# A change to a kernel

A Trainium2 kernel in raw Bass. Each change is traced through the code before it is run; then its result is given, and at the end why.

## The inputs

From the reference program:

~~~python
kernel_name = 'mk_seq_preln_d2_jaxref_r8_48b223'
~~~

The reference program's inputs, by name, type and shape:

~~~text
L0_attn_x: float32 [32, 256, 128]
L0_attn_Wq: float32 [128, 128]
L0_attn_Wk: float32 [128, 128]
L0_attn_Wv: float32 [128, 128]
L0_attn_Wu: float32 [128, 128]
L0_ffn_w1: float32 [128, 512]
L0_ffn_b1: float32 [512]
L0_ffn_w2: float32 [512, 128]
L0_ffn_b2: float32 [128]
L1_attn_wq: float32 [128, 128]
L1_attn_wk: float32 [128, 128]
L1_attn_wv: float32 [128, 128]
L1_attn_wo: float32 [128, 128]
L1_ffn_wqkv: float32 [2, 128, 1536]
L1_ffn_q_scale: float32 [2, 64]
L1_ffn_k_scale: float32 [2, 64]
L1_ffn_wo: float32 [2, 512, 128]
L1_ffn_ln_g: float32 [2, 128]
L1_ffn_ln_b: float32 [2, 128]
L1_ffn_w1: float32 [2, 128, 682]
L1_ffn_b1: float32 [2, 682]
L1_ffn_w2: float32 [2, 341, 128]
L1_ffn_b2: float32 [2, 128]
~~~

## The kernel

This version passes the check below. Parts that the changes do not touch are left out, as marked.

~~~python
import numpy as np
from contextlib import ExitStack
import concourse.bass as bass
from concourse import mybir
BATCH, SEQ, DIM = 32, 256, 128
STREAMS = 6
P = 128
TT = SEQ // P
H16, HD8 = 16, 8
GROUPS = H16 // 4
FF0 = 512
HEADS, HD, INNER = 8, 64, 512
PAIRS = HEADS // 2
WINDOW = 64
LAYERS = 2
KEPT_X, KEPT_Y = 6, 4
HID = int(DIM * 4 * 2 / 3)
HTILES = [(0, 128), (128, 128), (256, HID - 256)]
EPS = 1e-5
NEG = -1e30
SCALE0 = 1.0 / float(np.sqrt(DIM))
SCALE1 = 1.0 / float(np.sqrt(HD8))
def shape_constants():
    f = np.float32
    tri = np.where(np.arange(P)[None, :] > np.arange(P)[:, None], f(NEG), f(0)).astype(f)
    i1 = P + np.arange(P)[:, None]
    j1 = WINDOW + np.arange(SEQ - WINDOW)[None, :]
    band = np.where((i1 < j1) | (i1 > j1 + WINDOW), f(NEG), f(0)).astype(f)
    masks = np.concatenate([tri, band], axis=1)
    t = np.arange(SEQ, dtype=f)
    freq1 = (f(1) / f(10000.0) ** (np.arange(0, HD8, 2, dtype=f) / f(HD8))).astype(f)
    ang1 = np.outer(t, freq1).astype(f)
    cos1 = np.repeat(np.cos(ang1), 2, axis=1)
    sin1 = np.stack([-np.sin(ang1), np.sin(ang1)], axis=-1).reshape(SEQ, HD8)
    rope1 = np.concatenate([cos1, sin1], axis=1).astype(f)
    half = np.arange(0, HD, 2, dtype=f)
    freq2 = (f(1) / f(10000.0) ** (half / f(HD))).astype(f)
    ang2 = (t[:, None] * freq2[None, :]).astype(f)
    base = (half + f(0.4 * HD)) / f(1.4 * HD)
    power = (t - SEQ // 2) / f(WINDOW // 2)
    scale = (base[None, :] ** power[:, None]).astype(f)
    cos2, sin2 = np.cos(ang2).astype(f), np.sin(ang2).astype(f)
    qk_scale = f(8.0)
    def table(c, s):
        return np.concatenate([c, c, -s, s], axis=1)
    rope2 = np.concatenate([table(cos2 * scale * qk_scale, sin2 * scale * qk_scale),
                            table(cos2 / scale, sin2 / scale)], axis=1).astype(f)
    return {"c_ident": np.eye(P, dtype=f), "c_masks": masks, "c_rope1": rope1, "c_rope2": rope2}
ATTN0, ATTN1, LOCAL0, LOCAL1, FEED0, FEED1 = range(STREAMS)
ROUNDS = 26
FIRST = {
    "tensor": (
        "0000000000000000000000000000000000000000000000111100000010000111010011000000100000011100001001100111"
        "1000101111002222111112221001022202222220111100112222222220000100202111000002222220000102202221101102"
        "1121000110110022111112222210144442220222221111010140442002222224132220000333003332023330003333300222"
        "2221110000210202220211011200110333333333130113113002222333333111110013333312222223011110311444402222"
        "2444002222222242255551353335000050020250001233"
    ),
    "scalar": (
        "0000000000000000000000000000000000000000001110000000010010000111100000000000000011111100001111111000"
        "0000011110022111111222221001002222222211112222222220000000200220000111111002222220000122222111111000"
        "0000111102220021111112222214444122200111122222004442222222322200000003330033322000033300333332222221"
        "1111100001222221111000000110333333333301111332220022211111133333300133333122222211110044444222224442"
# ... lines 64 to 87 left out
TURNS = {
# ... lines 89 to 109 left out
LAST = {
# ... lines 111 to 151 left out
FIRST_BANKS = (
# ... lines 153 to 159 left out
BANKS = (
# ... lines 161 to 163 left out
LAST_BANKS = (
# ... lines 165 to 170 left out
STEADY_FILLERS = {(ATTN0, "scores", 1): (3, 0), (ATTN0, "maxes", 1): (3, 1), (ATTN1, "scores", 0): (3, 0), (LOCAL0, "qkv2", 0): (2, 0)}
END_FILLERS = {
# ... lines 173 to 177 left out
NBANKS = 8
class Unit:
    def __init__(self, kind, part=0, source=None, **counts):
        self.kind, self.part, self.source = kind, part, source
        self.uses = counts.pop("bank", 0)
        self.raises = counts
        self.at, self.buffers = {}, []
def norm_units(source):
    return [Unit("stats", source=source, bn_done=2, moments=2, var_eps=1, rstd=1),
            Unit("apply", source=source, **({"passed_on": 1} if source == "z" else {"normed": 1}))]
# ... lines 188 to 196 left out
    def scores(g):
        return Unit("scores", g, bank=4, **(dict(masked=4) if rotary else {}))
    def mix(g):
        return Unit("mix", g, bank=1)
# ... lines 201 to 206 left out
    def qkv(n):
        return Unit("qkv2", n, bank=1, **(dict(sq_ready=1, sums=1, raw_ready=1) if n % 3 < 2 else {}))
    def cosine(u):
        return Unit("cos2", u, cos_part=1)
    def add(u):
        return Unit("add2", u, rot_sum=1)
    def norms(t):
        return Unit("norms2", t, ss_ready=1, rn_ready=1)
    def scale(u):
        return Unit("scale2", u, rope_ready=1)
# ... lines 217 to 222 left out
    def turn_p(u):
        return Unit("turn_p", u, bank=1)
    def mix2(u):
        return Unit("mix2", u, bank=1)
# ... lines 227 to 229 left out
def feed_units(last):
    units = [Unit("shift_rows", rows_in=2 * 16, rows_left=1)] + norm_units("h")
    units += [Unit("turn", source="gained", bank=1)]
    units += [Unit("up2", c, bank=1, gelu_done=1) for c in range(len(HTILES))]
    units += [Unit("down2", bank=1, plus_bias=1)]
    if last:
        units += [Unit("finish", out_ready=1)]
    return units
# ... lines 238 to 254 left out
def max_part(k, part):
    if k == ATTN1 and part == 0:
        return 0, 0, GROUPS
    n = part + 1 if k == ATTN1 else part
    return n // 2, 2 * (n % 2), 2
def plan():
# ... lines 261 to 264 left out
    def order(engine):
        queues = [iter([u for units in sequences for (stream, n), u in units.items() if stream == k]) for k in range(STREAMS)]
        return [next(queues[int(k)]) for k in FIRST[engine] + ROUNDS * TURNS[engine] + LAST[engine]]
    orders = {engine: order(engine) for engine in TURNS}
    banks, count = iter(FIRST_BANKS + ROUNDS * BANKS + LAST_BANKS), {}
    for u in orders["tensor"]:
        u.at = dict(count)
        u.buffers = []
        for i in range(u.uses):
            b = int(next(banks))
            count["bank", b] = count.get(("bank", b), 0) + 1
# ... lines 276 to 279 left out
def fused_block(nc, x, wqkv0, w1_0, b1_0, w2_0, b2_0, wqkv1, wo1, wqkv2, q_scale, k_scale, wo2,
                ln_g, ln_b, w1_2, b1_2, w2_2, b2_2, c_ident, c_masks, c_rope1, c_rope2, out):
    f32, f32r = mybir.dt.float32, mybir.dt.float32r
    ALU, ACT, AX = mybir.AluOpType, mybir.ActivationFunctionType, mybir.AxisListType
    x_rows = x.rearrange("b (t p) d -> b p t d", p=P)
    out_rows = out.rearrange("b (t p) d -> b p t d", p=P)
    with ExitStack() as ctx:
        def sb(name, shape, dt=f32):
            return ctx.enter_context(nc.sbuf_tensor(name, shape, dt))
        def pb(name, shape):
            return ctx.enter_context(nc.psum_tensor(name, shape, f32))
        def sem(name):
            return ctx.enter_context(nc.semaphore(name))
        ident_r = sb("ident_r", [P, P], f32r)
        ident = ident_r[:].bitcast(f32)
        masks = sb("masks", [P, P + SEQ - WINDOW], f32r)
        causal = masks[:, 0:P]
        band1 = masks[:, P:P + SEQ - WINDOW]
        band0 = masks[:, P + WINDOW:2 * P + WINDOW]
        wqkv_sb = sb("wqkv_sb", [P, 2, 3 * DIM])
        wo1_sb = sb("wo1_sb", [P, DIM])
        w1_0_sb = sb("w1_0_sb", [P, FF0])
        b1_0_sb = sb("b1_0_sb", [P, FF0 // P])
        w2_0_sb = sb("w2_0_sb", [P, FF0 // P, DIM])
        b2_0_sb = sb("b2_0_sb", [P, DIM])
        wqkv2_sb = sb("wqkv2_sb", [P, LAYERS, 3 * INNER])
        wo2_sb = sb("wo2_sb", [P, LAYERS, INNER // P, DIM])
        w1_2_sb = sb("w1_2_sb", [P, LAYERS, 2 * HID])
        b1_2_sb = sb("b1_2_sb", [P, LAYERS, 2, 3])
        w2_2_sb = sb("w2_2_sb", [P, LAYERS, 3, DIM])
        b2_2_sb = sb("b2_2_sb", [P, LAYERS, DIM])
        lng_sb = sb("lng_sb", [P, LAYERS])
        lnb_sb = sb("lnb_sb", [P, LAYERS])
        rope1_sb = sb("rope1_sb", [P, TT, 2, HD8])
        minus_half = sb("minus_half", [P, 2 * HEADS])
        eps_tile = sb("eps_tile", [P, TT])
        rope2_sb = sb("rope2_sb", [P, LAYERS, TT, 2, 2, HD])
        xin = sb("xin", [P, TT, DIM])
        xout = sb("xout", [P, TT, DIM])
        XB = sb("XB", [P, KEPT_X, TT, DIM])
        YB = sb("YB", [P, KEPT_Y, TT, DIM])
# ... lines 321 to 326 left out
        QB = sb("QB", [P, 2, TT, H16, 32])
        KB = sb("KB", [P, 2, TT, H16, 32])
        qT = sb("qT", [P, 2, GROUPS, SEQ], f32r)
        kT = sb("kT", [P, 2, GROUPS, SEQ], f32r)
        V = sb("V", [P, 2, TT, H16, 16])
# ... lines 332 to 339 left out
        hS = sb("hS", [P, 2, SEQ + 1])
        rawA = sb("rawA", [P, 2, 1024])
        rawB = sb("rawB", [P, 2, 1024])
        V2 = sb("V2", [P, 2, TT, INNER])
        rawQ = sb("rawQ", [P, 2, PAIRS * SEQ])
        qT2 = rawQ[:, :, :].rearrange("p l (c q) -> p l c q", c=PAIRS)
        kT2 = sb("kT2", [P, 2, PAIRS, SEQ])
        rawP = sb("rawP", [P, 2, HEADS * P])
# ... lines 348 to 352 left out
        rn = sb("rn", [P, 2, TT, 2, HEADS])
        q2 = rawA[:, :, 0:1024].rearrange("p l (t n) -> p l t n", t=TT)
        k2 = rawB[:, :, :].rearrange("p l (t n) -> p l t n", t=TT)
        probs2 = [[raw[:, l, 0:640].rearrange("p (e n) -> p e n", e=2) for raw in (rawA, rawQ)] for l in range(LAYERS)]
        o2T = rawB[:, :, :].rearrange("p l (c q) -> p l c q", c=PAIRS)
        feed_h = sb("feed_h", [P, 2, TT, DIM])
        feed_hT = sb("feed_hT", [P, 2, SEQ])
        up2T = sb("up2T", [P, 2, len(HTILES), SEQ])
        two_in_P0 = rawP[:, :, :].rearrange("p l (u n) -> p l u n", u=2)
        sines = [rawQ[:, :, :].rearrange("p l (u n) -> p l u n", u=2), two_in_P0]
        squares = [P1[:, :, :, WINDOW * (m + 1):WINDOW * (m + 2)] for m in range(2)]
        h = [probs_in[:, n:n + TT * DIM].rearrange("p (t d) -> p t d", t=TT) for n in (1024, 3072)]\
            + [None, None] + [feed_h[:, l] for l in range(LAYERS)]
        hT = [probs_in[:, n:n + SEQ] for n in (0, 2048)] + [None, None] + [feed_hT[:, l] for l in range(LAYERS)]
        X0 = probs_in[:, 2 * SEQ:2 * SEQ + TT * DIM].rearrange("p (t d) -> p t d", t=TT)
        att = h
        biased = h
        ident_in = rawC[:, 0, 0:P]
        masks_in = rawA[:, 0, 0:P + SEQ - WINDOW]
        scales_in = rawB[:, 0, 0:2 * LAYERS * HD].rearrange("p (m l d) -> p m l d", m=2, l=LAYERS)
        rope2_in = rawB[:, 1, 0:TT * 4 * HD].rearrange("p (t m c d) -> p t m c d", t=TT, m=2, c=2)
        psum = [pb(f"bank{b}", [P, 512]) for b in range(NBANKS)]
        orders, sequences = plan()
        rises = {}
        for u in sequences[0].values():
            for name, n in u.raises.items():
                rises[name, u.stream] = rises.get((name, u.stream), 0) + n
        raised = {(name, k): sem(f"{name}_{k}") for (name, k), n in rises.items() if n}
        full = [sem(f"bank{b}_full") for b in range(NBANKS)]
        emptied = [sem(f"bank{b}_emptied") for b in range(NBANKS)]
        EARLY, REST = 0, 1
        loaded = [sem("loaded_early"), sem("loaded_rest")]
        N_LOADS = [0, 0]
        x_loaded, stored = sem("x_loaded"), sem("stored")
        setup_pool, setup_act, setup_dve = sem("setup_pool"), sem("setup_act"), sem("setup_dve")
        paced = sem("paced")
        staged = sem("staged")
        def sig(name, u):
            return raised[name, u.stream]
        def so_far(name, u):
            return u.at.get((name, u.stream), 0)
        def of_sequence(name, k, u, behind=0):
            return rises[name, k] * (u.sequence + 1 - behind)
        def fellow(u, k, kind, part=None):
            return [v for (stream, n), v in sequences[u.sequence].items()
                    if stream == k and v.kind == kind and (part is None or v.part == part)][-1]
        def taken_by_last(u, kind):
            if u.sequence == 0:
                return []
            return taken([v for (stream, n), v in sequences[u.sequence - 1].items() if stream == u.stream and v.kind == kind][-1])
        def earlier(u, kind, part=None):
            mine = [v for (stream, n), v in sequences[u.sequence].items()
                    if stream == u.stream and n < u.number and v.kind == kind and (part is None or v.part == part)]
            return max(mine, key=lambda v: v.number)
        def free(u):
            return [(("bank", b), count) for b, count in u.buffers]
        def taken(u):
            return [(("bank", b), count + 1) for b, count in u.buffers]
        def newest(*groups):
            counts = [c for group in groups for c in group]
            return [(emptied[c[1]], max(n for b, n in counts if b == c)) for c in dict(counts)]
        def uses(u, n=0):
            return u.buffers[n][1]
        def tile(u, n=0):
            return psum[u.buffers[n][0]]
        def has_emptied(u, n=0):
            return emptied[u.buffers[n][0]]
        def has_filled(u, n=0):
            return full[u.buffers[n][0]]
        def x_of(u):
            return XB[:, u.sequence % KEPT_X]
        def y_of(u):
            return YB[:, u.sequence % KEPT_Y]
        def run(engine, unit, rest=None):
            waited = rest is None
            for u in orders[engine]:
                if not waited and (u.stream != ATTN0 or u.sequence > 0):
                    rest()
                    waited = True
                unit(u)
        block = ctx.enter_context(nc.Block())
        @block.sync
        def _(sp):
            def load(dst, src, p=REST):
                sp.dma_start(dst, src).then_inc(loaded[p], 16)
                N_LOADS[p] += 1
            sp.sem_inc(stored, 16)
            sp.dma_start(xin[:], x_rows[0]).then_inc(x_loaded, 16)
            load(ident_in, c_ident, EARLY)
            load(masks_in, c_masks, EARLY)
            load(wqkv_sb[:, 0], wqkv0, EARLY)
            load(w1_0_sb[:], w1_0, EARLY)
            load(b1_0_sb[:], b1_0, EARLY)
            load(w2_0_sb[:], w2_0.rearrange("(c p) d -> p c d", p=P), EARLY)
            load(b2_0_sb[:], b2_0.partition_broadcast(P), EARLY)
            load(wqkv_sb[:, 1], wqkv1)
            load(wo1_sb[:], wo1)
            load(rope1_sb[:], c_rope1.rearrange("(t p) (c d) -> p t c d", p=P, c=2))
            load(rope2_in, c_rope2.rearrange("(t p) (m c d) -> p t m c d", p=P, m=2, c=2))
            load(wqkv2_sb[:], wqkv2.rearrange("l k n -> k l n"))
            load(lng_sb[:], ln_g)
            load(lnb_sb[:], ln_b)
            load(b1_2_sb[:], b1_2)
            load(w1_2_sb[:], w1_2.rearrange("l k n -> k l n"))
            for l in range(LAYERS):
                load(scales_in[:, 0, l, :], q_scale[l].partition_broadcast(P))
                load(scales_in[:, 1, l, :], k_scale[l].partition_broadcast(P))
                load(b2_2_sb[:, l, :], b2_2[l].partition_broadcast(P))
                load(wo2_sb[:, l], wo2[l].rearrange("(c p) d -> p c d", p=P))
                for c, (at, n) in enumerate(HTILES):
                    load(w2_2_sb[0:n, l, c, :], w2_2[l, at:at + n, :])
            def unit(u):
                k, l = u.stream, (u.stream - LOCAL0) % LAYERS
                if u.kind == "residual" and u.sequence + 1 < BATCH:
                    sp.wait_ge(sig("resid", u), so_far("resid", u) + 1)
                    sp.sem_inc(paced, 1)
                    sp.dma_start(xin[:], x_rows[u.sequence + 1]).then_inc(x_loaded, 16)
                elif u.kind == "shift_rows":
                    for sem, count in newest(taken(fellow(u, LOCAL0 + l, "project2")), taken_by_last(u, "down2")):
                        sp.wait_ge(sem, count)
                    sp.sem_inc(paced, 1)
                    sp.dma_start(h[k][0:1, 1, 64:DIM], y_of(u)[P - 1:P, 0, 64:DIM]).then_inc(sig("rows_in", u), 16)
                    sp.dma_start(h[k][1:P, :, 64:DIM], y_of(u)[0:P - 1, :, 64:DIM]).then_inc(sig("rows_in", u), 16)
                elif u.kind == "finish":
                    sp.wait_ge(sig("out_ready", u), so_far("out_ready", u) + 1)
                    sp.sem_inc(paced, 1)
                    sp.dma_start(out_rows[u.sequence], xout[:]).then_inc(stored, 16)
            run("sync", unit)
            sp.wait_ge(stored, 16 * BATCH + 16)
        ALL_LOADED = [16 * n for n in N_LOADS]
        PRESETS = [7, 15]
        CLEARED = NBANKS
        @block.gpsimd
        def _(pool):
            nc.gpsimd.memset(minus_half[:], -0.5).then_inc(setup_pool, 1)
            nc.gpsimd.memset(eps_tile[:], EPS).then_inc(setup_pool, 1)
            def preset(k):
                so_many = PRESETS[k] - 5
                nc.gpsimd.memset(QB[:, k], 0.0).then_inc(setup_pool, 1)
                nc.gpsimd.memset(KB[:, k], 0.0).then_inc(setup_pool, 1)
                nc.gpsimd.memset(V[:, k], 0.0).then_inc(setup_pool, 1)
                pool.wait_ge(setup_pool, so_many + 3)
                nc.gpsimd.memset(V[:, k, :, :, HD8:HD8 + 1], 1.0).then_inc(setup_pool, 1)
                nc.gpsimd.memset(KB[:, k, :, :, 24:26], 1.0).then_inc(setup_pool, 1)
            preset(ATTN0)
            for b in range(NBANKS):
                pool.sem_inc(emptied[b], 1)
            pool.wait_ge(setup_pool, PRESETS[EARLY])
            pool.wait_ge(loaded[EARLY], ALL_LOADED[EARLY])
            def rest():
                nc.gpsimd.memset(P1[:], 0.0).then_inc(setup_pool, 1)
                nc.gpsimd.memset(hS[:], 0.0).then_inc(setup_pool, 1)
                nc.gpsimd.memset(ss[:], 1e-24).then_inc(setup_pool, 1)
                preset(ATTN1)
                pool.wait_ge(loaded[REST], ALL_LOADED[REST])
                pool.wait_ge(staged, 4 * LAYERS)
            def unit(u):
# ... lines 510 to 536 left out
                elif u.kind in ("down0", "down2"):
# ... lines 538 to 544 left out
                    old, bias = (X0, b2_0_sb[:]) if u.kind == "down0" else (y_of(u), b2_2_sb[:, l])
                    nc.gpsimd.tensor_tensor(biased[k], old, bias.unsqueeze(1).broadcast_to([P, TT, DIM]), ALU.add)\
                        .then_inc(sig("plus_bias", u), 1)
                elif u.kind == "cos2":
                    t, m = u.part // 2, u.part % 2
                    raw = (q2, k2)[m][:, l, t, :].rearrange("p (h d) -> p h d", h=HEADS)
                    tab = rope2_sb[:, l, t, m, 0, :].unsqueeze(1).broadcast_to([P, HEADS, HD])
                    src = earlier(u, "qkv2", 3 * t + m)
                    pool.wait_ge(sig("raw_ready", src), so_far("raw_ready", src) + 1)
# ... lines 554 to 562 left out
                elif u.kind == "norms2":
                    t = u.part
                    pool.wait_ge(sig("ss_ready", u), so_far("ss_ready", u) + 1)
                    nc.gpsimd.tensor_tensor(rn[:, l, t].rearrange("p m h -> p (m h)"), ss_kept[:, l, t].rearrange("p m h -> p (m h)"),
                                            minus_half[:], ALU.pow).then_inc(sig("rn_ready", u), 1)
                elif u.kind == "finish":
                    for sem, count in newest(taken(earlier(u, "down2"))):
                        pool.wait_ge(sem, count)
                    pool.wait_ge(stored, 16 * (u.sequence + 1))
                    nc.gpsimd.tensor_tensor(xout[:], x_of(u), y_of(u), ALU.add).then_inc(sig("out_ready", u), 1)
            run("gpsimd", unit, rest)
        @block.scalar
        def _(act):
            act.wait_ge(loaded[EARLY], ALL_LOADED[EARLY])
            nc.scalar.activation(ident_r[:], ident_in, ACT.Copy).then_inc(setup_act, 1)
            nc.scalar.activation(masks[:], masks_in, ACT.Copy).then_inc(setup_act, 1)
            act.wait_ge(setup_pool, PRESETS[EARLY])
            def rest():
                act.wait_ge(loaded[REST], ALL_LOADED[REST])
                act.wait_ge(setup_pool, PRESETS[REST])
                act.wait_ge(staged, 4 * LAYERS)
            def unit(u):
                k, l = u.stream, (u.stream - LOCAL0) % LAYERS
                if u.kind == "turn":
                    act.wait_ge(has_filled(u), uses(u))
                    src = tile(u)[:, 0:SEQ]
                    if u.source == "gained":
                        nc.scalar.activation(hT[k], src, ACT.Identity, bias=lnb_sb[:, l:l + 1], scale=lng_sb[:, l:l + 1])\
                            .then_inc(has_emptied(u), 1)
                    else:
                        nc.scalar.activation(hT[k], src, ACT.Copy).then_inc(has_emptied(u), 1)
                elif u.kind == "shift":
                    act.wait_ge(has_filled(u), uses(u))
                    src = tile(u)
                    nc.scalar.activation(hS[0:64, l, 0:SEQ], src[0:64, 0:SEQ], ACT.Copy)
                    nc.scalar.activation(hS[64:128, l, 1:SEQ + 1], src[64:128, 0:SEQ], ACT.Copy)\
                        .then_inc(has_emptied(u), 1)
                elif u.kind == "qkv":
                    t = u.part
                    src = tile(u)
                    act.wait_ge(has_filled(u), uses(u))
                    nc.scalar.activation(V[:, k, t, :, 0:HD8], src[:, 2 * DIM:3 * DIM].rearrange("p (h d) -> p h d", h=H16),
                                         ACT.Copy).then_inc(sig("v_ready", u), 1)
                    qk = src[:, 0:2 * DIM]
                    if k == ATTN1:
                        act.wait_ge(sig("rot_done", u), so_far("rot_done", u) + 1)
                        qk = cosine1[:, t]
                    q, kk = (qk[:, m * DIM:(m + 1) * DIM].rearrange("p (h d) -> p h d", h=H16).unsqueeze(2)
                             .broadcast_to([P, H16, 2, HD8]) for m in range(2))
                    nc.scalar.activation(QB[:, k, t, :, 0:16].bitcast(f32r).rearrange("p h (a d) -> p h a d", a=2), q, ACT.Copy)
                    last = nc.scalar.activation(KB[:, k, t, :, :].bitcast(f32r).rearrange("p h (a d) -> p h a d", a=2)[:, :, :, 0:HD8],
                                                kk, ACT.Copy)
                    last.then_inc(sig("hi_ready", u), 1)
                elif u.kind in ("turn_q", "turn_k", "turn_q2", "turn_k2"):
                    act.wait_ge(has_filled(u), uses(u))
                    dst = {"turn_q": qT[:, k % 2], "turn_k": kT[:, k % 2], "turn_q2": qT2[:, l % 2], "turn_k2": kT2[:, l % 2]}[u.kind]
                    nc.scalar.activation(dst[:, 2 * u.part:2 * u.part + 2, :].rearrange("p g q -> p (g q)"), tile(u)[:],
                                         ACT.Copy).then_inc(has_emptied(u), 1)
                elif u.kind == "scores":
                    for e in range(4):
                        act.wait_ge(has_filled(u, e), uses(u, e))
                        if k == ATTN0:
                            dst, src = probs[k][:, :, e, :], tile(u, e)[:].rearrange("p (t q) -> p t q", t=TT)
# ... lines 626 to 629 left out
                elif u.kind == "up0":
                    act.wait_ge(has_filled(u), uses(u))
                    for e in range(2):
                        c = 2 * u.part + e
# ... lines 634 to 636 left out
                elif u.kind == "qkv2":
                    t, m = u.part // 3, u.part % 3
                    act.wait_ge(has_filled(u), uses(u))
                    if m < 2:
                        if t == 1:
# ... lines 642 to 662 left out
                elif u.kind == "turn_p":
                    act.wait_ge(has_filled(u), uses(u))
                    nc.scalar.activation(probs2[l][u.part // 2 % 2][:, u.part % 2, :], tile(u)[:, 0:320], ACT.Copy)\
                        .then_inc(has_emptied(u), 1)
                elif u.kind == "up2":
                    c, n = u.part, HTILES[u.part][1]
                    act.wait_ge(has_filled(u), uses(u))
                    nc.scalar.activation(up2T[0:n, l, c, :], tile(u)[0:n, SEQ:2 * SEQ], ACT.Gelu,
                                         bias=b1_2_sb[0:n, l, 1, c:c + 1]).then_inc(sig("gelu_done", u), 1)
            run("scalar", unit, rest)
        @block.vector
        def _(dve):
            for t in psum:
                nc.vector.memset(t[:], 0.0).then_inc(setup_dve, 1)
            dve.wait_ge(loaded[EARLY], ALL_LOADED[EARLY])
            dve.wait_ge(setup_pool, PRESETS[EARLY])
            def rest():
                dve.wait_ge(loaded[REST], ALL_LOADED[REST])
                dve.wait_ge(setup_pool, PRESETS[REST])
                for l in range(LAYERS):
                    for t in range(TT):
                        for m in range(2):
                            sc = scales_in[:, m, l, :]
                            nc.vector.tensor_tensor(rope2_sb[:, l, t, m, 0, :], rope2_in[:, t, m, 0, :], sc, ALU.mult)
                            nc.vector.tensor_tensor(rope2_sb[:, l, t, m, 1, 0:32], rope2_in[:, t, m, 1, 0:32], sc[:, 32:64], ALU.mult)
                            nc.vector.tensor_tensor(rope2_sb[:, l, t, m, 1, 32:64], rope2_in[:, t, m, 1, 32:64], sc[:, 0:32], ALU.mult)\
                                .then_inc(staged, 1)
                dve.wait_ge(staged, 4 * LAYERS)
            def unit(u):
# ... lines 692 to 695 left out
                if u.kind == "stats":
# ... lines 697 to 709 left out
                    for t in range(TT):
                        nc.vector.bn_stats(bn[:, k, t, :], rows[:, t, :]).then_inc(sig("bn_done", u), 1)
                    for t in range(TT):
                        dve.wait_ge(sig("bn_done", u), so_far("bn_done", u) + t + 1)
# ... lines 714 to 731 left out
                elif u.kind == "qkv":
                    t, s = u.part, tile(u)
                    dve.wait_ge(has_filled(u), uses(u))
                    nc.vector.memset(QB[:, k, t, :, 24:26], 0.0)
                    qk = s[:, 0:2 * DIM]
# ... lines 737 to 754 left out
                elif u.kind == "maxes":
                    t, first, many = max_part(k, u.part)
                    for e in range(4):
                        head = 4 * first + e
                        dve.wait_ge(has_filled(u, e), uses(u, e))
                        nc.vector.reduce_max(negmax[:, k, t, head:head + 4 * many - 3:4],
                                             tile(u, e)[:, :].rearrange("p (h k) -> p h k", h=many), AX.X, negate=True)\
# ... lines 762 to 771 left out
                elif u.kind == "mix":
                    dve.wait_ge(has_filled(u), uses(u))
                    nc.vector.tensor_copy(oT[:, k, u.part, :], tile(u)[:, 0:SEQ]).then_inc(has_emptied(u), 1)
                elif u.kind == "mix2":
                    dve.wait_ge(has_filled(u), uses(u))
                    nc.vector.tensor_copy(o2T[:, l, 2 * u.part:2 * u.part + 2, :].rearrange("p c q -> p (c q)"), tile(u)[:])\
                        .then_inc(has_emptied(u), 1)
                elif u.kind == "attn_out":
                    t = u.part
                    dve.wait_ge(has_filled(u), uses(u))
                    heads = tile(u)[:, :].rearrange("p (h c) -> p h c", c=32)
                    nc.vector.reciprocal(recip[:, k, t, :], heads[:, :, HD8]).then_inc(sig("rec_done", u), 1)
# ... lines 784 to 791 left out
                elif u.kind in ("project1", "project2", "down0", "down2"):
# ... lines 793 to 796 left out
                    if u.kind == "down0" and u.sequence >= KEPT_X:
                        dve.wait_ge(raised["out_ready", FEED1], of_sequence("out_ready", FEED1, u, behind=KEPT_X))
                    dve.wait_ge(has_filled(u), uses(u))
                    nc.vector.tensor_tensor(dst, tile(u)[:, 0:SEQ].rearrange("p (t d) -> p t d", t=TT), old, ALU.add)\
                        .then_inc(has_emptied(u), 1)
# ... lines 802 to 820 left out
                elif u.kind == "scale2":
# ... lines 822 to 826 left out
                    rot = (q2, k2)[m][:, l, t, :].rearrange("p (h d) -> p h d", h=HEADS)
                    nc.vector.tensor_tensor(rot, rot, rn[:, l, t, m, :].unsqueeze(2).broadcast_to([P, HEADS, HD]), ALU.mult)\
                        .then_inc(sig("rope_ready", u), 1)
                elif u.kind == "scores2":
                    for b in range(u.uses):
                        src = tile(u, b)[:, :]
                        if u.part == 0:
                            dst, src = negmax[:, k, 0, b:HEADS:2], src.rearrange("p (h k) -> p h k", h=PAIRS)
                        else:
                            h0 = 4 * (b // 2) + b % 2
                            dst, src = negmax[:, k, 1, h0:h0 + 3:2], src.rearrange("p (h k) -> p h k", h=2)[:, :, 0:SEQ - WINDOW]
                        dve.wait_ge(has_filled(u, b), uses(u, b))
                        nc.vector.reduce_max(dst, src, AX.X, negate=True).then_inc(sig("max_done", u), 1)
                elif u.kind == "norm2":
                    own = slice(4 * u.part, 4 * u.part + 4)
                    first, second = (taken(earlier(u, "scores2", n)) for n in range(2))
                    for sem, count in newest(*((first, second[0:2]) if u.part == 0 else (second[2:4],))):
                        dve.wait_ge(sem, count)
                    nc.vector.reciprocal(recip[:, k, :, own], expsum[:, l, :, own]).then_inc(sig("rec_done", u), 1)
                    dve.wait_ge(sig("rec_done", u), so_far("rec_done", u) + 1)
                    for t, part, n in ((0, P0[:, l, own], P), (1, P1[:, l, own, WINDOW:SEQ], SEQ - WINDOW)):
                        last = nc.vector.tensor_tensor(part, part, recip[:, k, t, own].unsqueeze(2).broadcast_to([P, 4, n]), ALU.mult)
                    last.then_inc(sig("p_ready", u), 1)
                elif u.kind == "up2":
                    c, n = u.part, HTILES[u.part][1]
                    dve.wait_ge(sig("gelu_done", u), so_far("gelu_done", u) + 1)
                    nc.vector.scalar_tensor_tensor(up2T[0:n, l, c, :], tile(u)[0:n, 0:SEQ], b1_2_sb[0:n, l, 0, c:c + 1],
                                                   up2T[0:n, l, c, :], ALU.add, ALU.mult).then_inc(has_emptied(u), 1)
            run("vector", unit, rest)
        @block.tensor
        def _(pe):
            pe.wait_ge(loaded[EARLY], ALL_LOADED[EARLY])
            pe.wait_ge(setup_pool, PRESETS[EARLY])
            pe.wait_ge(setup_act, 2)
            pe.wait_ge(setup_dve, CLEARED)
            def rest():
                pe.wait_ge(loaded[REST], ALL_LOADED[REST])
                pe.wait_ge(setup_pool, PRESETS[REST])
                pe.wait_ge(staged, 4 * LAYERS)
            mm, turn = nc.tensor.matmul, nc.tensor.transpose
            def unit(u):
                k, l = u.stream, (u.stream - LOCAL0) % LAYERS
                def of(kind, *parts):
                    return [taken(earlier(u, kind, part)) for part in parts or (None,)]
                fillers, spare = STEADY_FILLERS.get((k, u.kind, u.part), (0, 0))
                if u.sequence > 0 or u.number > 2:
                    fillers = END_FILLERS.get((u.sequence, k), {}).get((u.kind, u.part), fillers)
                if fillers:
                    for sem, count in newest(free(u)[spare:spare + 1]):
                        pe.wait_ge(sem, count)
                    for _ in range(fillers):
                        mm(tile(u, spare)[:].rearrange("p (a k) -> p a k", a=4), ident_r[:],
                           ident_r[:].unsqueeze(1).broadcast_to([P, 4, P]), start=True, stop=True, skip_group_check=True)
                if u.kind in ("turn", "shift"):
                    needs = [free(u)]
# ... lines 882 to 898 left out
                elif u.kind == "qkv":
                    t = u.part
                    for sem, count in newest(*of("turn"), free(u)):
                        pe.wait_ge(sem, count)
                    mm(tile(u)[:, 0:3 * DIM], hT[k][:, t * P:(t + 1) * P], wqkv_sb[:, k], start=True, stop=True)\
                        .then_inc(has_filled(u), 1)
                elif u.kind in ("turn_q", "turn_k"):
# ... lines 906 to 916 left out
                        g = 2 * u.part + e
                        for t in range(TT):
                            last = turn(tile(u)[:, e * SEQ + t * P:e * SEQ + (t + 1) * P],
                                        src[:, k, t, 4 * g:4 * g + 4, :].rearrange("p h c -> p (h c)"), ident)
                    last.then_inc(has_filled(u), 1)
                elif u.kind == "maxes":
                    needs = [free(u)]
                    if u.part == 0:
                        needs += of("turn_q", 0, 1) + of("turn_k", 0, 1)
                    t, first, many = max_part(k, u.part)
                    for sem, count in newest(*needs):
                        pe.wait_ge(sem, count)
                    whole = k == ATTN1 and t == 0
                    keys = P if whole else SEQ
                    if whole:
                        for e in range(4):
                            mm(tile(u, e)[:], ident_r[:], causal.unsqueeze(1).broadcast_to([P, 4, P]), start=True, stop=False,
                               skip_group_check=True)
                    for i in range(many):
                        for e in range(4):
                            rows = slice(32 * e, 32 * e + 32)
                            last = mm(tile(u, e)[:, i * keys:(i + 1) * keys], qT[rows, k, first + i, t * P:(t + 1) * P],
                                      kT[rows, k, first + i, 0:keys], start=not whole and i == 0, stop=True, skip_group_check=True)
                            if i == many - 1 and (whole or k == ATTN0):
                                last.then_inc(has_filled(u, e), 1)
                    if k == ATTN1 and t == 1:
                        for e in range(4):
                            mm(tile(u, e)[:].rearrange("p (a k) -> p a k", a=2)[:, :, P:SEQ], ident_r[:],
                               causal.unsqueeze(1).broadcast_to([P, 2, P]), start=False, stop=True, skip_group_check=True)\
                                .then_inc(has_filled(u, e), 1)
                elif u.kind == "scores":
                    g = u.part
                    for sem, count in newest(*(of("turn_q", 0, 1) if u.part == 0 else []), free(u)):
                        pe.wait_ge(sem, count)
                    for t in range(TT):
                        q0 = P if k == ATTN1 and t == 1 else 0
                        for e in range(4):
                            rows = slice(32 * e, 32 * e + 32)
                            last = mm(tile(u, e)[:, t * SEQ:t * SEQ + SEQ - q0], kT[rows, k, g, t * P:(t + 1) * P],
                                      qT[rows, k, g, q0:SEQ], start=True, stop=True, skip_group_check=True)
                            if t == 1:
                                last.then_inc(has_filled(u, e), 1)
                elif u.kind == "mix":
                    g = u.part
                    if g == 0:
# ... lines 962 to 970 left out
                    for t in range(TT):
                        q0 = P if k == ATTN1 and t == 1 else 0
                        for n in range(4):
                            part = probs[k][:, t, n, :] if k == ATTN0 else probs[k][:, n, t * SEQ:t * SEQ + SEQ - q0]
                            last = mm(tile(u)[32 * n:32 * n + 16, q0:SEQ], V[:, k, t, 4 * g + n, :], part, start=t == 0, stop=t == 1)
                    last.then_inc(has_filled(u), 1)
                elif u.kind == "attn_out":
# ... lines 978 to 989 left out
                elif u.kind == "up0":
                    for sem, count in newest(*of("turn"), free(u)):
                        pe.wait_ge(sem, count)
                    for e in range(2):
                        c = 2 * u.part + e
                        last = mm(tile(u)[:, e * SEQ:(e + 1) * SEQ], w1_0_sb[:, c * P:(c + 1) * P], hT[k],
                                  start=True, stop=True)
                    last.then_inc(has_filled(u), 1)
                elif u.kind == "down0":
                    for sem, count in newest(*of("up0", 0, 1), free(u)):
                        pe.wait_ge(sem, count)
                    for t in range(TT):
                        for c in range(FF0 // P):
                            last = mm(tile(u)[:, t * P:(t + 1) * P], up0T[:, c, t * P:(t + 1) * P], w2_0_sb[:, c, :],
                                      start=c == 0, stop=c == FF0 // P - 1)
                    last.then_inc(has_filled(u), 1)
                elif u.kind == "qkv2":
                    t, m = u.part // 3, u.part % 3
                    for sem, count in newest(*of("shift"), free(u)):
                        pe.wait_ge(sem, count)
                    mm(tile(u)[:], hS[:, l, t * P:(t + 1) * P], wqkv2_sb[:, l, m * INNER:(m + 1) * INNER],
                       start=True, stop=True).then_inc(has_filled(u), 1)
                elif u.kind in ("turn_q2", "turn_k2"):
                    src = q2 if u.kind == "turn_q2" else k2
# ... lines 1014 to 1016 left out
                        pe.wait_ge(sem, count)
                    for e in range(2):
                        pr = 2 * u.part + e
                        for t in range(TT):
                            last = turn(tile(u)[:, e * SEQ + t * P:e * SEQ + (t + 1) * P],
                                        src[:, l, t, pr * P:(pr + 1) * P], ident)
                    last.then_inc(has_filled(u), 1)
                elif u.kind == "scores2":
                    needs = [free(u)]
                    if u.part == 0:
                        needs += of("turn_q2", 0, 1) + of("turn_k2", 0, 1)
                    for sem, count in newest(*needs):
                        pe.wait_ge(sem, count)
                    if u.part == 0:
                        parts = [tile(u, b)[:].rearrange("p (a k) -> p a k", a=PAIRS) for b in range(2)]
                        mask, queries, keys = band0, slice(0, P), slice(0, P)
                    else:
                        parts = [tile(u, b)[:].rearrange("p (a k) -> p a k", a=2)[:, :, 0:SEQ - WINDOW] for b in range(4)]
                        mask, queries, keys = band1, slice(P, SEQ), slice(WINDOW, SEQ)
                    each = 2 * PAIRS // u.uses
                    for part in parts:
                        mm(part, ident_r[:], mask.unsqueeze(1).broadcast_to([P, each, keys.stop - keys.start]),
                           start=True, stop=False, skip_group_check=True)
                    for pr in range(PAIRS):
                        for e in range(2):
                            b, half = pr // each * 2 + e, slice(HD * e, HD * e + HD)
                            last = mm(parts[b][:, pr % each, :], qT2[half, l, pr, queries], kT2[half, l, pr, keys],
                                      start=False, stop=pr % each == each - 1, skip_group_check=True)
                            if pr % each == each - 1:
                                last.then_inc(has_filled(u, b), 1)
                elif u.kind == "turn_p":
                    if u.part % 4 == 0:
                        made = earlier(u, "norm2", u.part // 4)
                        pe.wait_ge(sig("p_ready", made), so_far("p_ready", made) + 1)
                    hd, bank = u.part, tile(u)
                    for sem, count in newest(free(u)):
                        pe.wait_ge(sem, count)
                    turn(bank[:, 0:P], P0[:, l, hd, :], ident)
                    turn(bank[:, P:2 * P], P1[:, l, hd, 0:P], ident)
                    turn(bank[:, P + WINDOW:2 * P + WINDOW], P1[:, l, hd, P:SEQ], ident).then_inc(has_filled(u), 1)
                elif u.kind == "mix2":
                    n = u.part
                    for sem, count in newest(*(of("qkv2", 2, 5) if n == 0 else []), *of("turn_p", *range(4 * n, 4 * n + 4)), free(u)):
                        pe.wait_ge(sem, count)
                    for i in range(2):
                        for q0, w, t, c0 in ((0, P + WINDOW, 0, 0), (P, P, 1, P + WINDOW)):
                            for e in range(2):
                                hd = 4 * n + 2 * i + e
                                at = i * SEQ + q0
                                last = mm(tile(u)[64 * e:64 * e + 64, at:at + w], V2[:, l, t, hd * HD:(hd + 1) * HD],
                                          probs2[l][i][:, e, c0:c0 + w], start=i == 0 and t == 0, stop=t == 1, skip_group_check=True)
                    last.then_inc(has_filled(u), 1)
                elif u.kind == "project2":
                    for sem, count in newest(*of("mix2", 0, 1), free(u)):
                        pe.wait_ge(sem, count)
                    for t in range(TT):
                        for c in range(PAIRS):
                            last = mm(tile(u)[:, t * P:(t + 1) * P], o2T[:, l, c, t * P:(t + 1) * P], wo2_sb[:, l, c, :],
                                      start=c == 0, stop=c == PAIRS - 1)
                    last.then_inc(has_filled(u), 1)
# ... lines 1077 to 1093 left out
def tiles_on_columns(b):
    out = np.zeros((P, LAYERS, 2, len(HTILES)), b.dtype)
    for c, (at, n) in enumerate(HTILES):
        out[0:n, :, :, c] = b.reshape(LAYERS, 2, HID)[:, :, at:at + n].transpose(2, 0, 1)
    return out
def kernel(**inputs):
# ... lines 1100 to 1115 left out
    args = [nc.dram_tensor(k, v.shape, mybir.dt.from_np(v.dtype), kind="ExternalInput").ap() for k, v in arrays.items()]
    args.append(nc.dram_tensor("out", (BATCH, SEQ, DIM), mybir.dt.float32, kind="ExternalOutput").ap())
# ... lines 1118 to 1121 left out
~~~

## The check

Each version is built for the chip and then run in the instruction-level simulator with its race detector on. The run must end, and the outputs must be finite and agree with the reference within bounds. A version can fail by a data race, a semaphore race, a deadlock, NaN or inf, wrong values, a read of memory that it has not written, or a refusal by the build. The simulator fills memory that was never written with NaN and refuses most reads of bytes that still belong to an earlier tile.

## Change 1, to the kernel above

~~~diff
--- before.py
+++ after.py
@@ -26,7 +26,11 @@
     i1 = P + np.arange(P)[:, None]
     j1 = WINDOW + np.arange(SEQ - WINDOW)[None, :]
     band = np.where((i1 < j1) | (i1 > j1 + WINDOW), f(NEG), f(0)).astype(f)
-    masks = np.concatenate([tri, band], axis=1)
+    def by_tile(a, rows):
+        cut = a.reshape(P // rows, rows, a.shape[1]).transpose(1, 0, 2).reshape(rows, -1)
+        return np.tile(cut, (P // rows, 1))
+    eye = np.eye(P, dtype=f)
+    masks = np.concatenate([by_tile(eye, 32), by_tile(tri, 32), by_tile(eye, HD), by_tile(band, HD)], axis=1)
     t = np.arange(SEQ, dtype=f)
     freq1 = (f(1) / f(10000.0) ** (np.arange(0, HD8, 2, dtype=f) / f(HD8))).astype(f)
     ang1 = np.outer(t, freq1).astype(f)
@@ -45,7 +49,7 @@
         return np.concatenate([c, c, -s, s], axis=1)
     rope2 = np.concatenate([table(cos2 * scale * qk_scale, sin2 * scale * qk_scale),
                             table(cos2 / scale, sin2 / scale)], axis=1).astype(f)
-    return {"c_ident": np.eye(P, dtype=f), "c_masks": masks, "c_rope1": rope1, "c_rope2": rope2}
+    return {"c_ident": eye, "c_masks": masks, "c_rope1": rope1, "c_rope2": rope2}
 ATTN0, ATTN1, LOCAL0, LOCAL1, FEED0, FEED1 = range(STREAMS)
 ROUNDS = 26
 FIRST = {
@@ -292,10 +296,11 @@
             return ctx.enter_context(nc.semaphore(name))
         ident_r = sb("ident_r", [P, P], f32r)
         ident = ident_r[:].bitcast(f32)
-        masks = sb("masks", [P, P + SEQ - WINDOW], f32r)
-        causal = masks[:, 0:P]
-        band1 = masks[:, P:P + SEQ - WINDOW]
-        band0 = masks[:, P + WINDOW:2 * P + WINDOW]
+        masks = sb("masks", [P, 10 * P + 2 * (SEQ - WINDOW)], f32r)
+        ident32 = masks[:, 0:4 * P].rearrange("p (j k) -> p j k", j=4)
+        causal32 = masks[:, 4 * P:8 * P].rearrange("p (j k) -> p j k", j=4)
+        ident64 = masks[:, 8 * P:10 * P].rearrange("p (j k) -> p j k", j=2)
+        band64 = masks[:, 10 * P:10 * P + 2 * (SEQ - WINDOW)].rearrange("p (j k) -> p j k", j=2)
         wqkv_sb = sb("wqkv_sb", [P, 2, 3 * DIM])
         wo1_sb = sb("wo1_sb", [P, DIM])
         w1_0_sb = sb("w1_0_sb", [P, FF0])
@@ -368,7 +373,7 @@
         att = h
         biased = h
         ident_in = rawC[:, 0, 0:P]
-        masks_in = rawA[:, 0, 0:P + SEQ - WINDOW]
+        masks_in = rawQ[:, :, :].rearrange("p l n -> p (l n)")[:, 0:10 * P + 2 * (SEQ - WINDOW)]
         scales_in = rawB[:, 0, 0:2 * LAYERS * HD].rearrange("p (m l d) -> p m l d", m=2, l=LAYERS)
         rope2_in = rawB[:, 1, 0:TT * 4 * HD].rearrange("p (t m c d) -> p t m c d", t=TT, m=2, c=2)
         psum = [pb(f"bank{b}", [P, 512]) for b in range(NBANKS)]
@@ -439,7 +444,6 @@
             sp.sem_inc(stored, 16)
             sp.dma_start(xin[:], x_rows[0]).then_inc(x_loaded, 16)
             load(ident_in, c_ident, EARLY)
-            load(masks_in, c_masks, EARLY)
             load(wqkv_sb[:, 0], wqkv0, EARLY)
             load(w1_0_sb[:], w1_0, EARLY)
             load(b1_0_sb[:], b1_0, EARLY)
@@ -447,6 +451,7 @@
             load(b2_0_sb[:], b2_0.partition_broadcast(P), EARLY)
             load(wqkv_sb[:, 1], wqkv1)
             load(wo1_sb[:], wo1)
+            load(masks_in, c_masks)
             load(rope1_sb[:], c_rope1.rearrange("(t p) (c d) -> p t c d", p=P, c=2))
             load(rope2_in, c_rope2.rearrange("(t p) (m c d) -> p t m c d", p=P, m=2, c=2))
             load(wqkv2_sb[:], wqkv2.rearrange("l k n -> k l n"))
@@ -575,10 +580,10 @@
         def _(act):
             act.wait_ge(loaded[EARLY], ALL_LOADED[EARLY])
             nc.scalar.activation(ident_r[:], ident_in, ACT.Copy).then_inc(setup_act, 1)
-            nc.scalar.activation(masks[:], masks_in, ACT.Copy).then_inc(setup_act, 1)
             act.wait_ge(setup_pool, PRESETS[EARLY])
             def rest():
                 act.wait_ge(loaded[REST], ALL_LOADED[REST])
+                nc.scalar.activation(masks[:], masks_in, ACT.Copy).then_inc(setup_act, 1)
                 act.wait_ge(setup_pool, PRESETS[REST])
                 act.wait_ge(staged, 4 * LAYERS)
             def unit(u):
@@ -857,10 +862,11 @@
         def _(pe):
             pe.wait_ge(loaded[EARLY], ALL_LOADED[EARLY])
             pe.wait_ge(setup_pool, PRESETS[EARLY])
-            pe.wait_ge(setup_act, 2)
+            pe.wait_ge(setup_act, 1)
             pe.wait_ge(setup_dve, CLEARED)
             def rest():
                 pe.wait_ge(loaded[REST], ALL_LOADED[REST])
+                pe.wait_ge(setup_act, 2)
                 pe.wait_ge(setup_pool, PRESETS[REST])
                 pe.wait_ge(staged, 4 * LAYERS)
             mm, turn = nc.tensor.matmul, nc.tensor.transpose
@@ -929,9 +935,11 @@
                     whole = k == ATTN1 and t == 0
                     keys = P if whole else SEQ
                     if whole:
-                        for e in range(4):
-                            mm(tile(u, e)[:], ident_r[:], causal.unsqueeze(1).broadcast_to([P, 4, P]), start=True, stop=False,
-                               skip_group_check=True)
+                        for j in range(4):
+                            for e in range(4):
+                                rows = slice(32 * e, 32 * e + 32)
+                                mm(tile(u, e)[:], ident32[rows, j, :], causal32[rows, j, :].unsqueeze(1).broadcast_to([32, 4, P]),
+                                   start=j == 0, stop=False, skip_group_check=True)
                     for i in range(many):
                         for e in range(4):
                             rows = slice(32 * e, 32 * e + 32)
@@ -940,10 +948,14 @@
                             if i == many - 1 and (whole or k == ATTN0):
                                 last.then_inc(has_filled(u, e), 1)
                     if k == ATTN1 and t == 1:
-                        for e in range(4):
-                            mm(tile(u, e)[:].rearrange("p (a k) -> p a k", a=2)[:, :, P:SEQ], ident_r[:],
-                               causal.unsqueeze(1).broadcast_to([P, 2, P]), start=False, stop=True, skip_group_check=True)\
-                                .then_inc(has_filled(u, e), 1)
+                        for j in range(4):
+                            for e in range(4):
+                                rows = slice(32 * e, 32 * e + 32)
+                                last = mm(tile(u, e)[:].rearrange("p (a k) -> p a k", a=2)[:, :, P:SEQ], ident32[rows, j, :],
+                                          causal32[rows, j, :].unsqueeze(1).broadcast_to([32, 2, P]), start=False, stop=j == 3,
+                                          skip_group_check=True)
+                                if j == 3:
+                                    last.then_inc(has_filled(u, e), 1)
                 elif u.kind == "scores":
                     g = u.part
                     for sem, count in newest(*(of("turn_q", 0, 1) if u.part == 0 else []), free(u)):
@@ -1029,14 +1041,18 @@
                         pe.wait_ge(sem, count)
                     if u.part == 0:
                         parts = [tile(u, b)[:].rearrange("p (a k) -> p a k", a=PAIRS) for b in range(2)]
-                        mask, queries, keys = band0, slice(0, P), slice(0, P)
+                        seen, queries, keys = slice(WINDOW, SEQ - WINDOW), slice(0, P), slice(0, P)
                     else:
                         parts = [tile(u, b)[:].rearrange("p (a k) -> p a k", a=2)[:, :, 0:SEQ - WINDOW] for b in range(4)]
-                        mask, queries, keys = band1, slice(P, SEQ), slice(WINDOW, SEQ)
+                        seen, queries, keys = slice(0, SEQ - WINDOW), slice(P, SEQ), slice(WINDOW, SEQ)
                     each = 2 * PAIRS // u.uses
-                    for part in parts:
-                        mm(part, ident_r[:], mask.unsqueeze(1).broadcast_to([P, each, keys.stop - keys.start]),
-                           start=True, stop=False, skip_group_check=True)
+                    for b in range(0, u.uses, 2):
+                        for j in range(2):
+                            for e in range(2):
+                                half = slice(HD * e, HD * e + HD)
+                                mm(parts[b + e], ident64[half, j, :],
+                                   band64[half, j, seen].unsqueeze(1).broadcast_to([HD, each, keys.stop - keys.start]),
+                                   start=j == 0, stop=False, skip_group_check=True)
                     for pr in range(PAIRS):
                         for e in range(2):
                             b, half = pr // each * 2 + e, slice(HD * e, HD * e + HD)
~~~

### Trace

**Step 1. The diff, hunk by hunk.**
- `shape_constants`: `c_masks` becomes four concatenated pieces from `by_tile`; `eye` is reused for `c_ident`.
- SBUF `masks` grows from 320 to `10 * P + 2 * (SEQ - WINDOW)` columns, with views `ident32`, `causal32`, `ident64`, `band64`.
- `masks_in` moves from `rawA` to the flattened `rawQ`.
- The load of `masks_in` moves from `loaded[EARLY]` to `loaded[REST]`.
- ACT: the mask copy, the second increment of `setup_act`, moves into `rest()`.
- PE: it waits for `setup_act` 1 at the start and 2 in `rest()`.
- PE `maxes`: the causal mask becomes four K=32 matmuls per bank, in all three parts of ATTN1.
- PE `scores2`: the band mask becomes two K=64 matmuls per bank.

**Step 2. Widths.** `by_tile(eye, 32)` gives 4·128 = 512 columns, `by_tile(tri, 32)` 512, `by_tile(eye, 64)` 2·128 = 256, and `by_tile(band, 64)` 2·192 = 384. The sum is 1664. The tensor has 1280 + 384 = 1664 columns. The views cover 0:512, 512:1024, 1024:1280 and 1280:1664, in the order of the concatenation. `rawQ` holds 2·1024 = 2048 columns per partition, and its `l` and `n` axes merge contiguously, so 0:1664 is inside it.

**Step 3. What each partition holds.** For `rows` = 32 the reshape is (4, 32, n), transposed to (32, 4, n), then tiled four times down. Partition 32e + r, block j, holds `a[32j + r, :]`. With e = 2, j = 3, r = 5, partition 69 holds row 101 in block 3. For `rows` = 64, partition 64e + r, block j, holds `a[64j + r, :]`. Each row tile therefore owns a full copy of the matrix, spread over its blocks.

**Step 4. Arithmetic of the causal mask, part 0.** A matmul computes lhsT.T @ rhs. Block j contributes the sum over r of `eye[32j+r, m] * tri[32j+r, n]`, which is `tri[m, n]` only for m in 32j..32j+31. Over j = 0..3 all 128 rows are covered once. The other products are zeros of finite numbers, so no NaN arises. The shapes are [32,128] stationary and [32,4,128] moving, giving 512 columns, one whole bank.

**Step 5. Accumulation flags there.** Does the restart at each j drop an earlier block? `start=j == 0` clears the bank's bits and overwrites all 512 columns; j = 1, 2, 3 have `start=False` and add. The score matmuls then have `start=not whole and i == 0`, which is False, for i = 0..3, and add too. The `has_filled` increment stays at i = 3, once per bank.

**Step 6. Part 1 of ATTN1.** `max_part` gives t = 1, many = 2 or the next pair. Score i = 0 starts the bank and writes columns 0:256; i = 1 writes 256:512 with clear bits and overwrites. The mask then adds to columns 128:256 and 384:512, with an operand of [32,2,128] against an output of [128,2,128]. The increment sits under `if j == 3`, once for each e. `many - 1 and (whole or k == ATTN0)` stays false here, so `full` rises by one as before. The Trainium skill's TensorE page states that matmuls complete in program order, so j = 3 finishing covers the other three.

**Step 7. PSUM conflicts between row tiles.** Could two row tiles write one bank at once? The skill's PSUM page calls that a collision. In ATTN1's `maxes`, bank e receives only `rows = slice(32 * e, 32 * e + 32)`, for mask and scores alike. The four banks come from four entries of `u.buffers`. Concurrent row tiles therefore hit distinct banks.

**Step 8. `scores2`, part 0.** `u.uses` indexes two banks and `each` = 4. The loop has b = 0 only; e = 0 fills `parts[0]` from partitions 0:64, e = 1 fills `parts[1]` from 64:128. `seen` = 64:192 is 128 keys, matching the moving shape [64,4,128]. The removed `band0` took columns P+64:2P+64 of the old table, the same band columns 64:192.

**Step 9. `scores2`, part 1.** Four banks, `each` = 2. b = 0 and b = 2 with e = 0, 1 reach banks 0..3 once per j. `seen` = 0:192 gives [64,2,192], equal to each part. Scores use `b = pr // each * 2 + e`: pr = 0 gives banks 0, 1; pr = 3 gives banks 2, 3. The bank parity equals e, and `half` follows e in both loops, so each bank has one row tile. j = 0 starts, j = 1 adds, scores add. The sum over two blocks rebuilds all 128 query rows.

**Step 10. Who writes `masks` before PE reads it?** The only writer is ACT's copy in `rest()`, after `act.wait_ge(loaded[REST], ALL_LOADED[REST])`. PE reads masks only in ATTN1 and LOCAL units. `run` calls `rest()` before any unit that is not ATTN0 in sequence 0, and PE's `rest()` holds `pe.wait_ge(setup_act, 2)`. ATTN0 units of sequence 0 use `ident_r` only, since `whole` needs ATTN1. The line that passes `rest` to PE's run is left out.

**Step 11. `setup_act` 1.** Could the mask copy meet this wait instead of the identity copy? Both increments come from ACT, whose queue is strict FIFO, and the identity copy is first. Value 1 means the identity has landed.

**Step 12. `rawQ` reused.** Who overwrites it while ACT still reads the staged masks? `qT2` is written by ACT after its own copy, but same-queue order alone is not completion. `turn_q2` also waits on `has_filled`, raised by a PE that has passed `setup_act` 2, which the copy raised on completion. The `sines` and `probs2` views belong to LOCAL work downstream of PE's `qkv2`; the sine-writing lines are left out. Pool's `rest` memsets P1, `hS`, `ss` and the ATTN1 presets, not `rawQ`. No printed line touches `rawQ` earlier, so the DMA write has no printed earlier user.

**Step 13. Load counts and deadlock.** `load` increments `N_LOADS[p]`, so both totals follow the move. EARLY waits need no mask any more. PE's `rest` waits on ACT's `rest`; ACT waits on REST DMAs already issued up front, then Pool's presets and DVE's `staged`. DVE's `rest` waits on REST loads and Pool presets. Pool raises the presets before waiting on `staged`. None of these waits for PE inside its `rest`. No cycle.

**Step 14. Legality and space.** 32-row slices at 0/32/64/96 and 64-row slices at 0/64 are legal row positions; f32r operands with 32 rows are already used for `qT` and `kT`. Operand pairs start on the same partition. `masks` grows by 1344·4 = 5376 bytes per partition. Printed tensors come to about 149 KiB, but P1, `probs_in`, `rawC` and others are left out, so the total cannot be formed; this remains the open risk.

**Step 15. Weighing.** No certain fault emerged. The riskiest new access is PE's read of the late-copied `masks`, closed by `pe.wait_ge(setup_act, 2)` in `rest()`; beside it stands the staging in `rawQ`, ordered through the same wait. The split sums reproduce the old masks exactly. The forecast is a pass, with SBUF space as the residual doubt.

Verdict before the run: it passes the check (chance of passing: 84 in 100).

### Result

The version passed the check. It also gave the right result on a Trainium2 chip.

## Why change 1 passed

A near version failed with a data race:

~~~text
PsumBankConflict: PSUM bank conflict (core 0): PE WRITE(bank2) and the earlier PE WRITE(bank2) both use PSUM bank 2, partitions 0-31, and nothing orders them: the earlier instruction is PE instruction #393 and engine PE is only synchronized with PE instructions through #387. PSUM collision: two Tensor Engine matmuls from different row tiles (stationary operands at SBUF partitions 32 and 0, tiling mode 32x128) write the same PSUM bank quadrant (partitions 0-127 and 0-127) without ordering. The PE array runs different row tiles of one tiling mode concurrently; on trn2 this is NRT error 1004 (PSUM_COLLISION) at 4 or more fp32 columns per matmul and silently wrong sums at 1-2 columns.
[cut]
~~~

From that version to this one (the hunks that bear on the fault; 6 others are left out):

~~~diff
--- before.py
+++ after.py
@@ -27,5 +27,9 @@
     j1 = WINDOW + np.arange(SEQ - WINDOW)[None, :]
     band = np.where((i1 < j1) | (i1 > j1 + WINDOW), f(NEG), f(0)).astype(f)
-    masks = np.concatenate([tri, band], axis=1)
+    def by_tile(a, rows):
+        cut = a.reshape(P // rows, rows, a.shape[1]).transpose(1, 0, 2).reshape(rows, -1)
+        return np.tile(cut, (P // rows, 1))
+    eye = np.eye(P, dtype=f)
+    masks = np.concatenate([by_tile(eye, 32), by_tile(tri, 32), by_tile(eye, HD), by_tile(band, HD)], axis=1)
     t = np.arange(SEQ, dtype=f)
     freq1 = (f(1) / f(10000.0) ** (np.arange(0, HD8, 2, dtype=f) / f(HD8))).astype(f)
@@ -293,8 +297,9 @@
         ident_r = sb("ident_r", [P, P], f32r)
         ident = ident_r[:].bitcast(f32)
-        masks = sb("masks", [P, P + SEQ - WINDOW], f32r)
-        causal = masks[:, 0:P]
-        band1 = masks[:, P:P + SEQ - WINDOW]
-        band0 = masks[:, P + WINDOW:2 * P + WINDOW]
+        masks = sb("masks", [P, 10 * P + 2 * (SEQ - WINDOW)], f32r)
+        ident32 = masks[:, 0:4 * P].rearrange("p (j k) -> p j k", j=4)
+        causal32 = masks[:, 4 * P:8 * P].rearrange("p (j k) -> p j k", j=4)
+        ident64 = masks[:, 8 * P:10 * P].rearrange("p (j k) -> p j k", j=2)
+        band64 = masks[:, 10 * P:10 * P + 2 * (SEQ - WINDOW)].rearrange("p (j k) -> p j k", j=2)
         wqkv_sb = sb("wqkv_sb", [P, 2, 3 * DIM])
         wo1_sb = sb("wo1_sb", [P, DIM])
@@ -930,9 +936,9 @@
                     keys = P if whole else SEQ
                     if whole:
-                        for part in range(4):
+                        for j in range(4):
                             for e in range(4):
                                 rows = slice(32 * e, 32 * e + 32)
-                                mm(tile(u, (e + part) % 4)[:], ident_r[rows, :], causal[rows].unsqueeze(1).broadcast_to([32, 4, P]),
-                                   start=part == 0, stop=False, skip_group_check=True)
+                                mm(tile(u, e)[:], ident32[rows, j, :], causal32[rows, j, :].unsqueeze(1).broadcast_to([32, 4, P]),
+                                   start=j == 0, stop=False, skip_group_check=True)
                     for i in range(many):
                         for e in range(4):
@@ -943,12 +949,12 @@
                                 last.then_inc(has_filled(u, e), 1)
                     if k == ATTN1 and t == 1:
-                        for part in range(4):
+                        for j in range(4):
                             for e in range(4):
-                                rows, b = slice(32 * e, 32 * e + 32), (e + part) % 4
-                                last = mm(tile(u, b)[:].rearrange("p (a k) -> p a k", a=2)[:, :, P:SEQ], ident_r[rows, :],
-                                          causal[rows].unsqueeze(1).broadcast_to([32, 2, P]), start=False, stop=part == 3,
+                                rows = slice(32 * e, 32 * e + 32)
+                                last = mm(tile(u, e)[:].rearrange("p (a k) -> p a k", a=2)[:, :, P:SEQ], ident32[rows, j, :],
+                                          causal32[rows, j, :].unsqueeze(1).broadcast_to([32, 2, P]), start=False, stop=j == 3,
                                           skip_group_check=True)
-                                if part == 3:
-                                    last.then_inc(has_filled(u, b), 1)
+                                if j == 3:
+                                    last.then_inc(has_filled(u, e), 1)
                 elif u.kind == "scores":
                     g = u.part
@@ -1036,16 +1042,16 @@
                     if u.part == 0:
                         parts = [tile(u, b)[:].rearrange("p (a k) -> p a k", a=PAIRS) for b in range(2)]
-                        mask, queries, keys = band0, slice(0, P), slice(0, P)
+                        seen, queries, keys = slice(WINDOW, SEQ - WINDOW), slice(0, P), slice(0, P)
                     else:
                         parts = [tile(u, b)[:].rearrange("p (a k) -> p a k", a=2)[:, :, 0:SEQ - WINDOW] for b in range(4)]
-                        mask, queries, keys = band1, slice(P, SEQ), slice(WINDOW, SEQ)
+                        seen, queries, keys = slice(0, SEQ - WINDOW), slice(P, SEQ), slice(WINDOW, SEQ)
                     each = 2 * PAIRS // u.uses
                     for b in range(0, u.uses, 2):
-                        for n in range(2):
+                        for j in range(2):
                             for e in range(2):
                                 half = slice(HD * e, HD * e + HD)
-                                mm(parts[b + (e + n) % 2], ident_r[half, :],
-                                   mask[half].unsqueeze(1).broadcast_to([HD, each, keys.stop - keys.start]),
-                                   start=n == 0, stop=False, skip_group_check=True)
+                                mm(parts[b + e], ident64[half, j, :],
+                                   band64[half, j, seen].unsqueeze(1).broadcast_to([HD, each, keys.stop - keys.start]),
+                                   start=j == 0, stop=False, skip_group_check=True)
                     for pr in range(PAIRS):
                         for e in range(2):
~~~

The change is most fragile where the mask matmuls shrink from 128 rows to 32 or 64 rows. Matmuls of different row tiles then run concurrently, and the Trainium skill's PSUM page says that row tiles must not write one bank at the same time. The full mask must still reach every bank.

`by_tile` gives each row tile its own copy of identity and mask in blocks j. `mm(tile(u, e)[:], ident32[rows, j, :], ...)` then needs only rows of tile e for bank e. `parts[b + e]` with `half` does the same for 64 rows. The score matmuls also pair e with bank e, so every bank is fed by one row tile.

The near version had a single copy of the rows and rotated banks: `tile(u, (e + part) % 4)` and `parts[b + (e + n) % 2]`. At part 0, e = 1 writes index 1, and at part 1, e = 0 writes index 1. That fits the message: stationary operands at partitions 32 and 0, mode 32x128, physical bank 2, the earlier instruction #393, PE synchronized only through #387. Later, part 3 with e = 1 writes index 0, which the score matmul of e = 0 then writes too. The 64-row form has the same pattern, but the message does not show it. The rule comes from both the message and the skill page.

The trace in hindsight. The forecast was right. Step 7 decided it, with step 9 for the 64-row banks: one row tile per bank.

Step 14 is false: "Printed tensors come to about 149 KiB". Recounted, they hold 39132 four-byte elements per partition, 156528 bytes or about 152.9 KiB; its growth of 5376 bytes is right.

Step 7's distinct banks rest on the left-out bank strings, step 10 on the left-out PE `run` line, and step 12 on left-out sine lines. The pass settles these for the simulator, and also the SBUF space left open in step 14. The chip run gave the right result as well.

To carry over. When a full-height matmul is split into row tiles on trn2, list for every PSUM bank which row tiles write it, including the matmuls that accumulate afterwards. If the split needs all operand rows in each bank, check that each row tile holds its own copy of them.
